# A change to a kernel

A Trainium2 kernel in raw Bass for eight cores. Each change is traced through the code before it is run; then its result is given, and at the end why.

## The inputs

From the reference program:

~~~python
kernel_name = 'mk_seq_preln_d1_jaxref_1024_676e24'
def setup_inputs(seed: int = 0):
    np.random.seed(seed)
    _w = jnp.asarray
    def _L0_attn_setup():
        import jax, jax.numpy as jnp
        import numpy as np
        key = jax.random.key(seed)
        k1, k2, k3 = jax.random.split(key, 3)
        B, S, D, N = (2, 2048, 1024, 16)
        H = D // N
        x = jax.random.normal(k1, (B, S, D), dtype=jnp.float32)
        W_qkv = jax.random.normal(k2, (N, D, 3 * H), dtype=jnp.float32) / np.sqrt(D).astype(np.float32)
        W_out = jax.random.normal(k3, (N, H, D), dtype=jnp.float32) / np.sqrt(D).astype(np.float32)
        return {'x': x, 'W_qkv': W_qkv, 'W_out': W_out}
    _L0_attn_in = _L0_attn_setup()
    def _L0_ffn_setup():
        import jax, jax.numpy as jnp
        import numpy as np
        B, S, D = (4, 2048, 1024)
        N_EXPERTS, EXPERT_SIZE = (16, 256)
        WIDTH = N_EXPERTS * EXPERT_SIZE
        key = jax.random.key(seed)
        k_x, k_w1, k_w2, k_g = jax.random.split(key, 4)
        x = jax.random.normal(k_x, (B, S, D), dtype=jnp.float32)
        w1 = jax.random.normal(k_w1, (D, WIDTH), dtype=jnp.float32) / np.sqrt(D).astype(np.float32)
        b1 = jnp.zeros((WIDTH,), dtype=jnp.float32)
        w2 = jax.random.normal(k_w2, (WIDTH, D), dtype=jnp.float32) / np.sqrt(WIDTH).astype(np.float32)
        b2 = jnp.zeros((D,), dtype=jnp.float32)
        return {'x': x, 'w1': w1, 'b1': b1, 'w2': w2, 'b2': b2}
    _L0_ffn_in = _L0_ffn_setup()
    _d = {
        "L0_attn_x": _L0_attn_in["x"],
        "L0_attn_W_qkv": _L0_attn_in["W_qkv"],
        "L0_attn_W_out": _L0_attn_in["W_out"],
        "L0_ffn_w1": _L0_ffn_in["w1"],
        "L0_ffn_b1": _L0_ffn_in["b1"],
        "L0_ffn_w2": _L0_ffn_in["w2"],
        "L0_ffn_b2": _L0_ffn_in["b2"],
    }
    _x0 = _d["L0_attn_x"]
    _d["L0_attn_x"] = jax.random.normal(jax.random.fold_in(jax.random.key(seed), 1), (8, 2048, 1024), dtype=_x0.dtype)
    del _x0
    return _d
~~~

## The kernel

This version passes the check below. Lines that stand in the diff are not repeated here, as marked.

~~~python
import numpy as np
from contextlib import ExitStack
import concourse.bass as bass
import concourse.mybir as mybir
from concourse.bass_utils import run_bass_kernel_spmd
F32 = mybir.dt.float32
BF16 = mybir.dt.bfloat16
AF = mybir.ActivationFunctionType
ALU = mybir.AluOpType
AP = bass.AP
S = 2048
D = 1024
NH = 16
HD = 64
NPAIR = NH // 2
TC = 16
DC = 8
W1N = 4096
NWW = 32
TF = 512
NG = S // TF
EPS = 1e-5
# ... lines 23 to 60 stand in the diff
    w2_d = nc.dram_tensor("w2", [W1N, D], F32, kind="ExternalInput")
    b2_d = nc.dram_tensor("b2", [1, D], F32, kind="ExternalInput")
    identf_d = nc.dram_tensor("identf", [128, 128], F32, kind="ExternalInput")
    maskd_d = nc.dram_tensor("maskd", [128, 128], F32, kind="ExternalInput")
    y_d = nc.dram_tensor("y", [S, D], F32, kind="ExternalOutput")
    w1b_d = nc.dram_tensor("w1b", [8, 128, DC * 512], BF16, kind="Internal")
    w2b_d = nc.dram_tensor("w2b", [128, NWW * D], BF16, kind="Internal")
    with ExitStack() as ctx:
        def sb(name, shape, dt):
            return ctx.enter_context(nc.sbuf_tensor(name, shape, dt))
        def sem(name):
            return ctx.enter_context(nc.semaphore(name))
        x_sb = sb("x_sb", [128, TC, D], F32)
        lnf_sb = sb("lnf_sb", [128, DC, S], BF16)
        wstage = sb("wstage", [128, 8, 1024], BF16)
        identb = sb("identb_sb", [128, 128], BF16)
        maskd = sb("maskd_sb", [128, 128], BF16)
# ... lines 78 to 100 stand in the diff
        lnf2_sb = sb("lnf2_sb", [128, 2, DC, TF], BF16)
        arena = ctx.enter_context(nc.psum_tensor([128, 8, 512], F32))
        AR = 8 * 512
        def bankap(b, n=512, row0=0, rows=128):
            return AP(arena, row0 * AR + b * 512, [[AR, rows], [1, n]])
        def w2ap(ww, col):
            if ww < 16:
                return AP(lnf_sb, ww * D + col, [[16 * D, 128], [1, 512]])
            return AP(w2hi_sb, (ww - 16) * D + col, [[16 * D, 128], [1, 512]])
        def slotap(s, dims):
            return AP(wstage, s * 1024, [[8 * 1024, 128]] + dims)
        x_in = [sem(f"x_in{i}") for i in range(4)]
# ... lines 113 to 119 stand in the diff
        b2_in, y_out = sem("b2_in"), sem("y_out")
        pe_wb, pe_tp, pe_v, pe_qk = sem("pe_wb"), sem("pe_tp"), sem("pe_v"), sem("pe_qk")
        pe_s, pe_pv = sem("pe_s"), sem("pe_pv")
        pe_f1, pe_f2 = sem("pe_f1"), sem("pe_f2")
        act_sd, act_lnf, act_v = sem("act_sd"), sem("act_lnf"), sem("act_v")
# ... lines 125 to 133 stand in the diff
                    e.wait_ge(x_in[q - 1], 16)
                e.dma_start(
                    AP(x_sb, q * 4 * D, [[TC * D, 128], [D, 4], [1, D]]),
                    AP(x_d, q * 4 * 128 * D, [[D, 128], [128 * D, 4], [1, D]]),
                ).then_inc(x_in[q], 16)
            e.dma_start(b1c_sb[:, :], b1_d.ap()).then_inc(b1_in, 16)
            def w1_load(n):
                e.dma_start(
                    slotap(4 * (n % 2), [[1, DC * 512]]),
                    AP(w1b_d, (n % 8) * 128 * DC * 512, [[DC * 512, 128], [1, DC * 512]]),
                ).then_inc(w1b_in[n % 2], 16)
            e.wait_ge(w1_cast, 16 * 8)
            for n in range(2):
                e.wait_ge(pe_qk, 48 + 16 * n)
                w1_load(n)
# ... lines 149 to 155 stand in the diff
                    AP(w2b_d, i * 8 * D, [[NWW * D, 128], [1, 8 * D]]),
                ).then_inc(w2b_in[i], 16)
            for g in range(NG):
                for n in range(8 * g + 2, min(8 * g + 10, 8 * NG)):
                    e.wait_ge(pe_f1, 4 * (n - 2) + 4)
                    w1_load(n)
                for i in range(8 * g, 8 * g + 8):
                    e.wait_ge(dve_y, i + 1)
                    e.dma_start(
                        AP(y_d, (i // 2) * 128 * D + 512 * (i % 2), [[D, 128], [1, 512]]),
                        x_sb[:, i // 2, 512 * (i % 2):512 * (i % 2) + 512],
                    ).then_inc(y_out, 16)
            e.wait_ge(b1_in, 16)
            for i in range(4):
                e.wait_ge(x_in[i], 16)
                e.wait_ge(w2b_in[i], 16)
            for i in range(2):
                e.wait_ge(w1b_in[i], 16 * 16)
            e.wait_ge(y_out, 16 * 8 * NG)
        def gpsimd(e):
            e.dma_start(identb[:, :], identf_d.ap()).then_inc(cst_in, 16)
            e.dma_start(maskd[:, :], maskd_d.ap()).then_inc(mask_in, 16)
            for k in range(4):
                if k == 0:
                    e.wait_ge(x_in[0], 16)
                e.dma_start(
                    slotap(2 * k, [[1024, 2], [1, 1024]]),
                    AP(wout_d, k * 256 * D, [[D, 128], [128 * D, 2], [1, D]]),
                ).then_inc(wout_in[k], 16)
# ... lines 185 to 215 stand in the diff
                e.tensor_add(x_sb[:, c, :], x_sb[:, c, :], WB_sb[:, :]).then_inc(pool_b2)
            e.wait_ge(cst_in, 16)
            e.wait_ge(mask_in, 16)
            e.wait_ge(w1_cast, 16 * 8)
            e.wait_ge(w2_cast, 16 * 8)
            for i in range(4):
# ... lines 222 to 227 stand in the diff
                for dc in range(DC):
                    mm = e.matmul(
                        AP(arena, bank * 512 + dc * 128, [[AR, 128], [1, 128]]),
                        lntm_sb[:, buf, dc * 128:(dc + 1) * 128], identb[:, :],
                        start=True, stop=True, skip_group_check=True)
# ... lines 233 to 240 stand in the diff
                    e.wait_ge(act_v, c - 1)
                for h in range(2):
                    for dc in range(DC):
                        if c == 0 and h == 0:
                            e.wait_ge(wv_in[dc], 16)
                        mm = e.matmul(
                            bankap(4 + 2 * (c % 2) + h),
                            lnf_sb[:, dc, c * 128:(c + 1) * 128],
                            wstage[:, dc, h * 512:(h + 1) * 512],
# ... lines 250 to 280 stand in the diff
                            AP(arena, (bank + h) * 512 + off, [[AR, 128], [1, 128]]),
# ... lines 282 to 299 stand in the diff
            for kc in range(DC):
                if kc % 2 == 0:
                    e.wait_ge(wout_in[kc // 2], 16)
                for h in range(2):
                    mm = e.matmul(
                        bankap(6 + h), ones_sb[:, 0:128],
                        wstage[:, kc, h * 512:(h + 1) * 512],
                        start=(kc == 0), stop=(kc == DC - 1), skip_group_check=True)
                if kc % 2 == 1:
                    mm.then_inc(pe_wb)
            e.wait_ge(cst_in, 16)
            for c in range(TC):
                e.wait_ge(dve_ln, c + 1)
                if c >= 2:
                    e.wait_ge(act_lnf, c - 1)
                transposes(c % 4, 2 * (c % 2))
                if c >= 2:
                    v_chunk(c - 2)
# ... lines 318 to 346 stand in the diff
                if t >= 2:
                    e.wait_ge(act_lnf, TC + t - 1)
                transposes(t, 4 + 2 * (t % 2))
            for g in range(NG):
                e.wait_ge(act_lnf, TC + 4 * g + 4)
                for ww in range(NWW):
                    n = NWW * g + ww
                    if ww % 4 == 0:
                        e.wait_ge(w1b_in[(n // 4) % 2], 16 * (n // 8 + 1))
                    if n >= 4:
                        e.wait_ge(dve_h1, n - 3)
                    for dc in range(DC):
                        mm = e.matmul(
                            bankap(ww % 4, TF),
                            AP(wstage, 4 * ((n // 4) % 2) * 1024 + dc * 512 + (ww % 4) * 128,
                               [[8 * 1024, 128], [1, 128]]),
                            lnf2_sb[:, g % 2, dc, :],
                            start=(dc == 0), stop=(dc == DC - 1), skip_group_check=True)
                    mm.then_inc(pe_f1)
                    if g + 1 < NG and ww in (16, 18, 20, 22):
                        t = (ww - 16) // 2
                        e.wait_ge(dve_ln, TC + 4 * (g + 1) + t + 1)
                        if t > 0:
                            e.wait_ge(act_lnf, TC + 4 * (g + 1) + t)
                        transposes(t, 4)
                for i in range(8 * g, 8 * g + 8):
                    c2, dh = (i // 2) % 4, i % 2
                    if i >= 2:
                        e.wait_ge(dve_y, i - 1)
                    for ww in range(NWW):
                        if i == 0 and ww % 8 == 0:
                            e.wait_ge(w2b_in[ww // 8], 16)
                        if i == 8 * g and ww >= 28:
                            e.wait_ge(dve_h1, NWW * g + ww + 1)
                        mm = e.matmul(
                            bankap(6 + dh), h1_sb[:, ww, 128 * c2:128 * c2 + 128],
                            w2ap(ww, 512 * dh),
                            start=(ww == 0), stop=(ww == NWW - 1), skip_group_check=True)
                    mm.then_inc(pe_f2)
        def scalar(e):
            def std(k, i0):
                e.wait_ge(dve_st, 4 * k + 4)
                e.activation(
                    AP(rsd_sb, i0 * 2, [[32, 128], [2, 4]]),
                    AP(bag_sb, i0 * 2 + 1, [[32, 128], [2, 4]]),
                    AF.Sqrt, bias=cst_sb[:, 0:1]).then_inc(act_sd)
            def lnf_evict(idx, dst, bank):
                e.wait_ge(pe_tp, idx + 1)
                e.activation(
                    dst, AP(arena, bank * 512, [[AR, 128], [128, 8], [1, 128]]),
                    AF.Identity).then_inc(act_lnf)
# ... lines 398 to 405 stand in the diff
            for c in range(TC):
                if c % 4 == 0 and c < 12:
                    std(c // 4 + 1, c + 4)
                lnf_evict(c, lnf_sb[:, :, c * 128:c * 128 + 128], 2 * (c % 2))
                if c >= 2:
# ... lines 411 to 441 stand in the diff
                    lnf_evict(
                        TC + 4 * g + t, lnf2_sb[:, g % 2, :, t * 128:t * 128 + 128],
                        4 + 2 * (t % 2) if g == 0 else 4)
        def vector(e):
            def stats(src, idx):
                pb = idx % 2
                e.drain()
                e.bn_stats(bst_sb[:, pb, 0:6], x_sb[:, src, 0:512])
                e.bn_stats(bst_sb[:, pb, 6:12], x_sb[:, src, 512:1024])
                e.drain()
                e.bn_aggr(bag_sb[:, idx, :], bst_sb[:, pb, :]).then_inc(dve_st)
            def rstd(k, i0):
                e.drain()
                e.wait_ge(act_sd, k + 1)
                e.reciprocal(
                    AP(rsd_sb, i0 * 2 + 1, [[32, 128], [2, 4]]),
                    AP(rsd_sb, i0 * 2, [[32, 128], [2, 4]])).then_inc(dve_rstd)
            def normalize(k, src, idx, buf, used):
                if used > 0:
                    e.wait_ge(pe_tp, used)
                e.drain()
                e.wait_ge(dve_rstd, k + 1)
                e.tensor_scalar(
                    lntm_sb[:, buf, :], x_sb[:, src, :],
# ... lines 466 to 504 stand in the diff
                    for c in range(4 * q, 4 * q + 4):
                        stats(c, c)
                    rstd(q, 4 * q)
                if q > 0:
                    for c in range(4 * q - 4, 4 * q):
# ... lines 510 to 548 stand in the diff
            for t in range(4):
                normalize(4, t, t, t, TC)
            e.wait_ge(b1_in, 16)
            for g in range(NG):
                i0 = 4 * ((g + 1) % 2)
                for ww in range(NWW):
                    e.wait_ge(pe_f1, NWW * g + ww + 1)
                    e.tensor_scalar(
                        h1_sb[:, ww, :], bankap(ww % 4, TF), b1c_sb[:, ww:ww + 1], 0.0,
                        op0=ALU.add, op1=ALU.max).then_inc(dve_h1)
                    if g + 1 < NG:
                        if ww in (1, 3, 5, 7):
                            t = ww // 2
                            stats(4 * (g + 1) + t, i0 + t)
                        if ww == 9:
                            rstd(5 + g, i0)
                        if ww in (11, 12, 13, 14):
                            t = ww - 11
                            normalize(5 + g, 4 * (g + 1) + t, i0 + t, t, TC + 4 * g + 4)
                for i in range(8 * g, 8 * g + 8):
                    c, dh = i // 2, i % 2
                    e.wait_ge(pe_f2, i + 1)
                    if dh == 0:
                        e.wait_ge(pool_b2, c + 1)
                    e.tensor_add(
                        x_sb[:, c, 512 * dh:512 * dh + 512], bankap(6 + dh),
                        x_sb[:, c, 512 * dh:512 * dh + 512]).then_inc(dve_y)
        with nc.Block() as block:
            block.sync(sync)
            block.gpsimd(gpsimd)
            block.tensor(tensor)
            block.vector(vector)
            block.scalar(scalar)
    return nc
def kernel(L0_attn_x, L0_attn_W_qkv, L0_attn_W_out, L0_ffn_w1, L0_ffn_b1,
# ... lines 584 to 589 stand in the diff
    w2 = np.ascontiguousarray(np.asarray(L0_ffn_w2, dtype=np.float32))
    b2 = np.ascontiguousarray(np.asarray(L0_ffn_b2, dtype=np.float32)).reshape(1, -1)
    identf = np.eye(128, dtype=np.float32)
    maskd = np.triu(np.full((128, 128), NEG, dtype=np.float32), 1)
    nc = build_program()
    in_maps = []
# ... lines 596 to 602 stand in the diff
    out = np.stack([np.asarray(r["y"]) for r in res.results], axis=0)
    return out
~~~

## The check

Each version is built for the chip and then run in the instruction-level simulator with its race detector on. The run must end, and the outputs must be finite and agree with the reference within bounds. A version can fail by a data race, a semaphore race, a deadlock, NaN or inf, wrong values, a read of memory that it has not written, or a refusal by the build. The simulator fills memory that was never written with NaN and refuses most reads of bytes that still belong to an earlier tile.

## Change 1, to the kernel above

~~~diff
--- before.py
+++ after.py
@@ -23,38 +23,21 @@
 NEG = -1e10
 STEPS = [(qb, j) for qb in range(4) for j in range(4 * qb + 4)]
 NST = len(STEPS)
-SCORE_BANK = (2, 6, 0)
-def pair_order(last):
-    front = []
-    si = kk = rc = 0
-    while si < NST:
-        if not last and rc in (11, 20, 29, 38):
-            front.append(("qk", kk, 2))
-            kk += 2
-        else:
-            front.append(("score", si, rc % 3))
-            si += 1
-        rc += 1
-    r = nse = npv = 0
-    while npv < NST:
-        if r < len(front) and nse - npv < 3:
-            yield front[r]
-            nse += front[r][0] == "score"
-            r += 1
-        else:
-            yield ("pv", npv, 0)
-            qb, j = STEPS[npv]
-            if j == 4 * qb + 3:
-                yield ("epilogue", qb, 0)
-            npv += 1
-def step_cols(si):
+NSTEP = NPAIR * NST
+FILL = [8 if j == 0 else 0 if j == 4 * qb + 3 else 1 for qb, j in STEPS]
+def step_cols(n):
+    pair, si = divmod(n, NST)
     qb, j = STEPS[si]
     qlo = max(128 * j, 512 * qb)
-    return qb, j, qlo, 512 * (qb + 1) - qlo, qlo - 512 * qb
+    return pair, qb, j, qlo, 512 * (qb + 1) - qlo, qlo - 512 * qb
+def is_last(n):
+    qb, j = STEPS[n % NST]
+    return j == 4 * qb + 3
 def build_program():
     nc = bass.Bass("TRN2", target_bir_lowering=False)
     x_d = nc.dram_tensor("x", [S, D], F32, kind="ExternalInput")
-    wqkv_d = nc.dram_tensor("wqkv", [NH, D, 3 * HD], F32, kind="ExternalInput")
+    wqk_d = nc.dram_tensor("wqk", [NPAIR, 128, DC * 256], F32, kind="ExternalInput")
+    wv_d = nc.dram_tensor("wv", [128, DC * D], F32, kind="ExternalInput")
     wout_d = nc.dram_tensor("wout", [NH, HD, D], F32, kind="ExternalInput")
     w1_d = nc.dram_tensor("w1", [D, W1N], F32, kind="ExternalInput")
     b1_d = nc.dram_tensor("b1", [128, NWW], F32, kind="ExternalInput")
@@ -78,23 +61,23 @@
         b1c_sb = sb("b1c_sb", [128, NWW], F32)
         ones_sb = sb("ones_sb", [128, 128], BF16)
         WB_sb = sb("WB_sb", [128, D], F32)
-        lntm_sb = sb("lntm_sb", [128, 4, D], BF16)
+        WBp_sb = sb("WBp_sb", [128, NPAIR, HD], F32)
+        with nc.sbuf_tensor("lntm_sb", [128, 4, D], BF16) as lntm_sb:
+            pass
+        osc_sb = sb("osc_sb", [128, 2, 1024], F32)
         bst_sb = sb("bst_sb", [128, 2, 12], F32)
         bag_sb = sb("bag_sb", [128, 16, 2], F32)
         rsd_sb = sb("rsd_sb", [128, 16, 2], F32)
-        cst_sb = sb("cst_sb", [128, 3], F32)
+        cst_sb = sb("cst_sb", [128, 1], F32)
         actx = ExitStack()
         def asb(name, shape, dt):
             return actx.enter_context(nc.sbuf_tensor(name, shape, dt))
-        v_all = asb("v_all", [128, TC, 1024], BF16)
-        vaug_h = asb("vaug_h", [128, 2, TC * 128], BF16)
+        v_all = asb("v_all", [128, TC, NPAIR, 192], BF16)
         qpair = asb("qpair", [128, 2, S], BF16)
         kpair = asb("kpair", [128, 2, S], BF16)
         p_sb = asb("p_sb", [128, 3, 1024], BF16)
-        rec_sb = asb("rec_sb", [64, 1024], F32)
-        oscr_sb = asb("oscr_sb", [128, 1024], F32)
-        onorm_sb = asb("onorm_sb", [64, 2, S], BF16)
-        tmp_sb = asb("tmp_sb", [128, TC, 64], BF16)
+        rec_sb = asb("rec_sb", [128, 512], F32)
+        t_sb = asb("t_sb", [128, TC, 128], BF16)
         actx.close()
         w2hi_sb = sb("w2hi_sb", [128, 16, D], BF16)
         h1_sb = sb("h1_sb", [128, NWW, TF], BF16)
@@ -113,7 +96,7 @@
         cst_in, mask_in, b1_in = sem("cst_in"), sem("mask_in"), sem("b1_in")
         wout_in = [sem(f"wout_in{i}") for i in range(4)]
         wv_in = [sem(f"wv_in{i}") for i in range(8)]
-        wqk_in = [sem(f"wqk_in{i}") for i in range(8)]
+        wqk_in = [sem(f"wqk_in{i}") for i in range(4)]
         w1_cast, w2_cast = sem("w1_cast"), sem("w2_cast")
         w1b_in = [sem(f"w1b_in{i}") for i in range(2)]
         w2b_in = [sem(f"w2b_in{i}") for i in range(4)]
@@ -125,9 +108,9 @@
         act_p, act_rec = sem("act_p"), sem("act_rec")
         dve_init, dve_wb, dve_st = sem("dve_init"), sem("dve_wb"), sem("dve_st")
         dve_rstd, dve_ln, dve_qk = sem("dve_rstd"), sem("dve_ln"), sem("dve_qk")
-        dve_vaug, dve_oc, dve_on = sem("dve_vaug"), sem("dve_oc"), sem("dve_on")
-        dve_perm, dve_h1, dve_y = sem("dve_perm"), sem("dve_h1"), sem("dve_y")
-        pool_b2 = sem("pool_b2")
+        dve_oc, dve_t = sem("dve_oc"), sem("dve_t")
+        dve_h1, dve_y = sem("dve_h1"), sem("dve_y")
+        pool_b2, pool_ones = sem("pool_b2"), sem("pool_ones")
         def sync(e):
             for q in range(4):
                 if q > 0:
@@ -149,7 +132,7 @@
             e.wait_ge(w2_cast, 16 * 8)
             for i in range(4):
                 if i == 2:
-                    e.wait_ge(dve_vaug, 2 * NPAIR)
+                    e.wait_ge(pe_pv, NSTEP)
                 buf = lnf_sb if i < 2 else w2hi_sb
                 e.dma_start(
                     AP(buf, (i % 2) * 8 * D, [[16 * D, 128], [1, 8 * D]]),
@@ -185,31 +168,32 @@
             for dc in range(DC):
                 e.wait_ge(pe_wb, dc // 2 + 1)
                 e.dma_start(
-                    slotap(dc, [[64, NH], [1, HD]]),
-                    AP(wqkv_d, dc * 128 * 192 + 128,
-                       [[192, 128], [D * 192, NH], [1, HD]]),
+                    slotap(dc, [[1, D]]), AP(wv_d, dc * D, [[DC * D, 128], [1, D]])
                 ).then_inc(wv_in[dc], 16)
-            for n in range(NH):
-                if n < 8:
+            e.memset(
+                AP(v_all, 64, [[TC * NPAIR * 192, 128], [192, TC * NPAIR], [1, 64]]), 1.0
+            ).then_inc(pool_ones)
+            e.wait_ge(dve_wb, 1)
+            e.dma_start(WB_sb[:, :], AP(b2_d, 0, [[0, 128], [1, D]])).then_inc(b2_in, 16)
+            for n in range(NPAIR):
+                if n == 0:
                     e.wait_ge(pe_v, TC)
-                else:
-                    e.wait_ge(pe_qk, 4 * (n - 8) + 4)
+                if n >= 4:
+                    e.wait_ge(pe_qk, 8 * (n - 4) + 8)
                 e.dma_start(
-                    slotap(n % 8, [[128, DC], [1, 128]]),
-                    AP(wqkv_d, n * D * 192, [[192, 128], [128 * 192, DC], [1, 128]]),
-                ).then_inc(wqk_in[n % 8], 16)
-                if n >= 8:
-                    k = n - 8
-                    e.dma_start(
-                        AP(w1b_d, k * 128 * DC * 512, [[DC * 512, 128], [512, DC], [1, 512]]),
-                        AP(w1_d, 512 * k, [[W1N, 128], [128 * W1N, DC], [1, 512]]),
-                    ).then_inc(w1_cast, 16)
-                    e.dma_start(
-                        AP(w2b_d, 4 * k * D, [[NWW * D, 128], [D, 4], [1, D]]),
-                        AP(w2_d, 4 * k * 128 * D, [[D, 128], [128 * D, 4], [1, D]]),
-                    ).then_inc(w2_cast, 16)
-            e.wait_ge(dve_perm, 4 * NPAIR)
-            e.dma_start(WB_sb[:, :], AP(b2_d, 0, [[0, 128], [1, D]])).then_inc(b2_in, 16)
+                    slotap(2 * (n % 4), [[1, DC * 256]]),
+                    AP(wqk_d, n * 128 * DC * 256, [[DC * 256, 128], [1, DC * 256]]),
+                ).then_inc(wqk_in[n % 4], 16)
+                if n >= 4:
+                    for k in range(2 * n - 8, 2 * n - 6):
+                        e.dma_start(
+                            AP(w1b_d, k * 128 * DC * 512, [[DC * 512, 128], [512, DC], [1, 512]]),
+                            AP(w1_d, 512 * k, [[W1N, 128], [128 * W1N, DC], [1, 512]]),
+                        ).then_inc(w1_cast, 16)
+                        e.dma_start(
+                            AP(w2b_d, 4 * k * D, [[NWW * D, 128], [D, 4], [1, D]]),
+                            AP(w2_d, 4 * k * 128 * D, [[D, 128], [128 * D, 4], [1, D]]),
+                        ).then_inc(w2_cast, 16)
             e.wait_ge(b2_in, 16)
             for c in range(TC):
                 e.wait_ge(dve_ln, TC + c + 1)
@@ -222,6 +206,7 @@
                 e.wait_ge(wout_in[i], 16)
             for i in range(8):
                 e.wait_ge(wv_in[i], 16)
+            for i in range(4):
                 e.wait_ge(wqk_in[i], 32)
         def tensor(e):
             def transposes(buf, bank):
@@ -233,8 +218,6 @@
                 mm.then_inc(pe_tp)
             def v_chunk(c):
                 e.wait_ge(act_lnf, c + 1)
-                if c == 0:
-                    e.wait_ge(dve_init, 3)
                 if c == 1:
                     e.wait_ge(dve_wb, 1)
                 if c >= 2:
@@ -250,31 +233,34 @@
                             start=(dc == 0), stop=(dc == DC - 1),
                             skip_group_check=True)
                 mm.then_inc(pe_v)
-            def qk_chunk(pair, ch):
-                n, g = 2 * pair + ch // 4, ch % 4
-                if g == 0:
-                    e.wait_ge(wqk_in[n % 8], 16 * (n // 8 + 1))
-                done = 8 * pair + ch
-                if done >= 2:
+            def qk(pair, m):
+                ch, dc = divmod(m, DC)
+                g, isk, done = ch // 2, ch % 2, 8 * pair + ch
+                if m == 0:
+                    e.wait_ge(wqk_in[pair % 4], 16 * (pair // 4 + 1))
+                if dc == 0 and done >= 2:
                     e.wait_ge(dve_qk, done - 1)
-                for dc in range(DC):
-                    mm = e.matmul(
-                        bankap(g % 2), wstage[:, n % 8, dc * 128:(dc + 1) * 128],
-                        lnf_sb[:, dc, g * 512:(g + 1) * 512],
-                        start=(dc == 0), stop=(dc == DC - 1), skip_group_check=True)
-                mm.then_inc(pe_qk)
-            def score(pair, si, bank):
-                _, j, qlo, w, off = step_cols(si)
-                pr = pair % 2
-                diag = qlo == 128 * j
+                mm = e.matmul(
+                    bankap(6 + isk),
+                    AP(wstage, (pair % 4) * 2048 + dc * 256 + isk * 128,
+                       [[8 * 1024, 128], [1, 128]]),
+                    lnf_sb[:, dc, g * 512:(g + 1) * 512],
+                    start=(dc == 0), stop=(dc == DC - 1), skip_group_check=True)
+                if dc == DC - 1:
+                    mm.then_inc(pe_qk)
+            def score(n):
+                pair, qb, j, qlo, w, off = step_cols(n)
+                pr, bank = pair % 2, 2 * (n % 2)
+                if n % NST == 0:
+                    e.wait_ge(dve_qk, 8 * pair + 8)
                 for h in range(2):
                     mm = e.matmul(
                         AP(arena, (bank + h) * 512 + off, [[AR, 128], [1, w]]),
                         kpair[h * 64:(h + 1) * 64, pr, j * 128:(j + 1) * 128],
                         qpair[h * 64:(h + 1) * 64, pr, qlo:qlo + w],
                         start=True, stop=True, skip_group_check=True)
-                if diag:
-                    if pair == 0 and si == 0:
+                if qlo == 128 * j:
+                    if n == 0:
                         e.wait_ge(mask_in, 16)
                     for h in range(2):
                         mm = e.matmul(
@@ -282,18 +268,13 @@
                             maskd[:, :], identb[:, :],
                             start=False, stop=True, skip_group_check=True)
                 mm.then_inc(pe_s)
-            def pv(pair, si):
-                qb, j, _, w, off = step_cols(si)
-                e.wait_ge(act_p, pair * NST + si + 1)
-                if j == 0:
-                    if 4 * pair + qb > 0:
-                        e.wait_ge(dve_oc, 2 * (4 * pair + qb))
-                    e.wait_ge(dve_vaug, 2 * pair + 2)
+            def pv(n):
+                pair, qb, j, _, w, off = step_cols(n)
                 for h in range(2):
                     mm = e.matmul(
                         AP(arena, (4 + h) * 512 + off, [[AR, 128], [1, w]]),
-                        vaug_h[:, h, j * 128:(j + 1) * 128],
-                        AP(p_sb, (si % 3) * 1024 + h * 512, [[3 * 1024, 128], [1, w]]),
+                        v_all[:, j, pair, 64 * h:64 * h + 128],
+                        AP(p_sb, (n % 3) * 1024 + h * 512, [[3 * 1024, 128], [1, w]]),
                         start=(j == 0), stop=(j == 4 * qb + 3), skip_group_check=True)
                 mm.then_inc(pe_pv)
             e.wait_ge(dve_init, 1)
@@ -318,29 +299,28 @@
             v_chunk(TC - 2)
             v_chunk(TC - 1)
             e.wait_ge(act_lnf, TC)
-            for ch in range(8):
-                qk_chunk(0, ch)
             e.wait_ge(act_v, TC)
-            for pair in range(NPAIR):
-                if pair == 0:
-                    free = [None, None, (dve_qk, 8)]
-                for kind, i, reg in pair_order(pair == NPAIR - 1):
-                    if kind == "score":
-                        if free[reg] is not None:
-                            e.wait_ge(*free[reg])
-                        if i == 0:
-                            e.wait_ge(dve_qk, 8 * pair + 8)
-                        score(pair, i, SCORE_BANK[reg])
-                        free[reg] = (act_p, pair * NST + i + 1)
-                    elif kind == "qk":
-                        if free[reg] is not None:
-                            e.wait_ge(*free[reg])
-                        qk_chunk(pair + 1, i)
-                        qk_chunk(pair + 1, i + 1)
-                        free[reg] = (dve_qk, 8 * pair + 8 + i + 2)
-                    elif kind == "pv":
-                        pv(pair, i)
-            e.wait_ge(act_p, NPAIR * NST)
+            for m in range(64):
+                qk(0, m)
+            score(0)
+            score(1)
+            e.wait_ge(pool_ones, 1)
+            for n in range(NSTEP):
+                pair, qb, j, _, _, _ = step_cols(n)
+                m = sum(FILL[:n % NST])
+                fill = range(m, m + FILL[n % NST]) if pair + 1 < NPAIR else ()
+                e.wait_ge(act_p, n + 1)
+                if n + 2 < NSTEP:
+                    score(n + 2)
+                if j == 0:
+                    for m in fill:
+                        qk(pair + 1, m)
+                    if n > 0:
+                        e.wait_ge(dve_oc, 2 * (4 * pair + qb))
+                pv(n)
+                if j > 0:
+                    for m in fill:
+                        qk(pair + 1, m)
             e.wait_ge(dve_oc, 8 * NPAIR)
             for t in range(4):
                 e.wait_ge(dve_ln, TC + t + 1)
@@ -398,8 +378,10 @@
             def v_evict(c):
                 e.wait_ge(pe_v, c + 1)
                 e.activation(
-                    v_all[:, c, 0:1024],
-                    AP(arena, (4 + 2 * (c % 2)) * 512, [[AR, 128], [1, 1024]]),
+                    AP(v_all, c * NPAIR * 192,
+                       [[TC * NPAIR * 192, 128], [192, NPAIR], [128, 2], [1, HD]]),
+                    AP(arena, (4 + 2 * (c % 2)) * 512,
+                       [[AR, 128], [128, NPAIR], [64, 2], [1, HD]]),
                     AF.Identity).then_inc(act_v)
             e.wait_ge(dve_init, 2)
             std(0, 0)
@@ -411,31 +393,28 @@
                     v_evict(c - 2)
             v_evict(TC - 2)
             v_evict(TC - 1)
-            for pair in range(NPAIR):
-                for kind, i, reg in pair_order(pair == NPAIR - 1):
-                    if kind == "score":
-                        _, _, _, w, off = step_cols(i)
-                        n = pair * NST + i
-                        e.wait_ge(pe_s, n + 1)
-                        if n >= 3:
-                            e.wait_ge(pe_pv, n - 2)
-                        e.activation(
-                            AP(p_sb, (i % 3) * 1024, [[3 * 1024, 128], [512, 2], [1, w]]),
-                            AP(arena, SCORE_BANK[reg] * 512 + off,
-                               [[AR, 128], [512, 2], [1, w]]),
-                            AF.Exp, scale=cst_sb[:, 1:2]).then_inc(act_p)
-                    elif kind == "epilogue":
-                        ep = 4 * pair + i
-                        e.wait_ge(dve_oc, 2 * ep + 2)
-                        if ep >= 1:
-                            e.wait_ge(dve_on, 2 * ep)
-                        e.activation(
-                            rec_sb[0:64, :], AP(oscr_sb, 64 * 1024, [[1024, 64], [1, 1024]]),
-                            AF.Ln)
-                        e.drain()
-                        e.activation(
-                            rec_sb[0:64, :], rec_sb[0:64, :],
-                            AF.Exp, scale=cst_sb[0:64, 2:3]).then_inc(act_rec)
+            def reciprocal(ep):
+                e.wait_ge(dve_oc, 2 * ep + 2)
+                if ep >= 1:
+                    e.wait_ge(dve_t, ep)
+                e.activation(rec_sb[0:64, :], osc_sb[64:128, ep % 2, 0:512], AF.Ln)
+                e.activation(rec_sb[64:128, :], osc_sb[0:64, ep % 2, 512:1024], AF.Ln)
+                e.drain()
+                e.activation(rec_sb[:, :], rec_sb[:, :], AF.Exp, scale=-1.0).then_inc(act_rec)
+            ep = 0
+            for n in range(NSTEP):
+                _, _, _, _, w, off = step_cols(n)
+                e.wait_ge(pe_s, n + 1)
+                if n >= 3:
+                    e.wait_ge(pe_pv, n - 2)
+                e.activation(
+                    AP(p_sb, (n % 3) * 1024, [[3 * 1024, 128], [512, 2], [1, w]]),
+                    AP(arena, 2 * (n % 2) * 512 + off, [[AR, 128], [512, 2], [1, w]]),
+                    AF.Exp, scale=0.125).then_inc(act_p)
+                if n >= 3 and is_last(n - 3):
+                    reciprocal(ep)
+                    ep += 1
+            reciprocal(ep)
             for g in range(NG):
                 std(4 + g, 4 * (g % 2))
                 for t in range(4):
@@ -466,39 +445,51 @@
                     bag_sb[:, idx, 0:1], rsd_sb[:, idx, 1:2],
                     op0=ALU.subtract, op1=ALU.mult).then_inc(dve_ln)
             def qk_evict(pair, ch):
-                hx, g, pr = ch // 4, ch % 4, pair % 2
+                dst = kpair if ch % 2 else qpair
+                g = ch // 2
                 e.wait_ge(pe_qk, 8 * pair + ch + 1)
                 e.tensor_copy(
-                    qpair[hx * 64:(hx + 1) * 64, pr, g * 512:(g + 1) * 512],
-                    bankap(g % 2, 512, 0, 64))
-                e.tensor_copy(
-                    kpair[hx * 64:(hx + 1) * 64, pr, g * 512:(g + 1) * 512],
-                    bankap(g % 2, 512, 64, 64)).then_inc(dve_qk)
-            def permute(pair):
-                for hx in range(2):
-                    n = 2 * pair + hx
-                    for h2 in range(2):
-                        lo, hi = h2 * 64, (h2 + 1) * 64
-                        e.drain()
+                    dst[:, pair % 2, g * 512:(g + 1) * 512], bankap(6 + ch % 2)
+                ).then_inc(dve_qk)
+            def o_copy(n):
+                pair, qb, _, _, _, _ = step_cols(n)
+                ep = 4 * pair + qb
+                e.wait_ge(pe_pv, n + 1)
+                for h in range(2):
+                    e.tensor_copy(
+                        osc_sb[:, ep % 2, h * 512:(h + 1) * 512], bankap(4 + h)
+                    ).then_inc(dve_oc)
+            def o_finish(ep):
+                pair, qb = divmod(ep, 4)
+                e.wait_ge(act_rec, ep + 1)
+                e.tensor_mul(
+                    AP(rec_sb, 0, [[512, 128], [32, 16], [1, 32]]),
+                    AP(rec_sb, 0, [[512, 128], [32, 16], [1, 32]]),
+                    AP(WBp_sb, pair * HD + 16 * qb, [[NPAIR * HD, 128], [1, 16], [0, 32]]))
+                e.drain()
+                for h in range(2):
+                    for par in range(2):
                         e.tensor_mul(
-                            tmp_sb[lo:hi, :, :],
-                            AP(onorm_sb, hx * S + h2, [[2 * S, 64], [2, TC], [32, 64]]),
-                            AP(WB_sb, 64 * n, [[D, 64], [0, TC], [1, 64]]))
-                        e.drain()
-                        e.tensor_add(
-                            x_sb[lo:hi, :, 64 * n:64 * n + 64],
-                            x_sb[lo:hi, :, 64 * n:64 * n + 64],
-                            tmp_sb[lo:hi, :, :]).then_inc(dve_perm)
+                            AP(t_sb, par * 64 * TC * 128 + h * 64 + 16 * qb,
+                               [[TC * 128, 64], [128, TC], [1, 16]]),
+                            AP(osc_sb, h * 64 * 2048 + (ep % 2) * 1024 + h * 512 + par,
+                               [[2048, 64], [2, TC], [32, 16]]),
+                            AP(rec_sb, h * 64 * 512 + par, [[512, 64], [2, TC], [32, 16]]))
+                e.drain()
+                xs = AP(x_sb, 128 * pair + 16 * qb, [[TC * D, 128], [D, TC], [64, 2], [1, 16]])
+                e.tensor_add(
+                    xs, xs,
+                    AP(t_sb, 16 * qb, [[TC * 128, 128], [128, TC], [64, 2], [1, 16]]),
+                ).then_inc(dve_t)
             e.memset(ones_sb[:, :], 1.0).then_inc(dve_init)
-            e.memset(cst_sb[:, 0:1], EPS)
-            e.memset(cst_sb[:, 1:2], 0.125)
-            e.memset(cst_sb[:, 2:3], -1.0).then_inc(dve_init)
-            e.memset(
-                AP(vaug_h, 64, [[2 * TC * 128, 128], [TC * 128, 2], [128, TC], [1, 64]]),
-                1.0).then_inc(dve_init)
+            e.memset(cst_sb[:, 0:1], EPS).then_inc(dve_init)
             e.wait_ge(pe_wb, 4)
             e.tensor_copy(
-                WB_sb[:, :], AP(arena, 6 * 512, [[AR, 128], [1, 1024]])).then_inc(dve_wb)
+                WBp_sb[0:64, :, :], AP(arena, 6 * 512, [[AR, 64], [128, NPAIR], [1, HD]]))
+            e.tensor_copy(
+                WBp_sb[64:128, :, :],
+                AP(arena, 64 * AR + 6 * 512 + 64, [[AR, 64], [128, NPAIR], [1, HD]])
+            ).then_inc(dve_wb)
             for q in range(5):
                 if q < 4:
                     e.wait_ge(x_in[q], 16)
@@ -510,39 +501,19 @@
                         normalize(q - 1, c, c, c % 4, c - 3)
             for ch in range(8):
                 qk_evict(0, ch)
-            for pair in range(NPAIR):
-                if pair == 0:
-                    e.wait_ge(act_v, TC)
-                else:
-                    e.wait_ge(pe_pv, NST * pair)
-                for hx in range(2):
-                    e.drain()
-                    e.tensor_copy(
-                        AP(vaug_h, hx * TC * 128, [[2 * TC * 128, 128], [128, TC], [1, 64]]),
-                        AP(v_all, 64 * (2 * pair + hx), [[TC * 1024, 128], [1024, TC], [1, 64]]),
-                    ).then_inc(dve_vaug)
-                if pair > 0:
-                    permute(pair - 1)
-                for kind, i, reg in pair_order(pair == NPAIR - 1):
-                    if kind == "qk":
-                        qk_evict(pair + 1, i)
-                        qk_evict(pair + 1, i + 1)
-                    elif kind == "epilogue":
-                        ep = 4 * pair + i
-                        e.wait_ge(pe_pv, NST * pair + 2 * (i + 1) * (i + 2))
-                        for h in range(2):
-                            e.drain()
-                            e.tensor_copy(
-                                AP(oscr_sb, h * 512, [[1024, 128], [1, 512]]),
-                                bankap(4 + h)).then_inc(dve_oc)
-                        e.drain()
-                        e.wait_ge(act_rec, ep + 1)
-                        for h in range(2):
-                            e.tensor_mul(
-                                AP(onorm_sb, h * S + i * 512, [[2 * S, 64], [1, 512]]),
-                                AP(oscr_sb, h * 512, [[1024, 64], [1, 512]]),
-                                rec_sb[0:64, h * 512:(h + 1) * 512]).then_inc(dve_on)
-            permute(NPAIR - 1)
+            ep = 0
+            for n in range(NSTEP):
+                pair, si = divmod(n, NST)
+                if n >= 4 and is_last(n - 4):
+                    o_finish(ep)
+                    ep += 1
+                if pair + 1 < NPAIR:
+                    for ch in range(sum(FILL[:si]) // DC, sum(FILL[:si + 1]) // DC):
+                        qk_evict(pair + 1, ch)
+                if is_last(n):
+                    o_copy(n)
+            e.drain()
+            o_finish(ep)
             for t in range(4):
                 stats(t, t)
             rstd(4, 0)
@@ -584,6 +555,12 @@
            L0_ffn_w2, L0_ffn_b2):
     x = np.ascontiguousarray(np.asarray(L0_attn_x, dtype=np.float32))
     wqkv = np.ascontiguousarray(np.asarray(L0_attn_W_qkv, dtype=np.float32))
+    wqk = np.ascontiguousarray(
+        wqkv[:, :, :128].reshape(NPAIR, 2, DC, 128, 2, HD).transpose(0, 3, 2, 4, 1, 5)
+    ).reshape(NPAIR, 128, DC * 256)
+    wv = np.ascontiguousarray(
+        wqkv[:, :, 128:].reshape(NH, DC, 128, HD).transpose(2, 1, 0, 3)
+    ).reshape(128, DC * D)
     wout = np.ascontiguousarray(np.asarray(L0_attn_W_out, dtype=np.float32))
     w1 = np.ascontiguousarray(np.asarray(L0_ffn_w1, dtype=np.float32))
     b1 = np.ascontiguousarray(np.asarray(L0_ffn_b1, dtype=np.float32).reshape(NWW, 128).T)
@@ -596,7 +573,7 @@
     for b in range(8):
         in_maps.append({
             "x": np.ascontiguousarray(x[b]),
-            "wqkv": wqkv, "wout": wout, "w1": w1, "b1": b1,
+            "wqk": wqk, "wv": wv, "wout": wout, "w1": w1, "b1": b1,
             "w2": w2, "b2": b2, "identf": identf, "maskd": maskd,
         })
     res = run_bass_kernel_spmd(nc, in_maps, core_ids=list(range(8)))
~~~

### Trace

1. Hunks in order.
- Schedule constants: `SCORE_BANK` and `pair_order` go; `FILL`, `NSTEP`, a flat `step_cols(n)` and `is_last` come.
- DRAM inputs: `wqk` and `wv` replace `wqkv`.
- SBUF: `WBp_sb` is new, `lntm_sb` is released at once so that `osc_sb` takes its place, `v_all` is 192 wide, `rec_sb` and `t_sb` are reshaped.
- Semaphores: four `wqk_in`; `dve_t` and `pool_ones` are new; `dve_vaug`, `dve_on` and `dve_perm` go.
- sync: the gate for `w2hi_sb` becomes `pe_pv`.
- gpsimd: contiguous weight loads, a ones memset, an earlier b2 load.
- tensor: `qk`, `score`, `pv` and a flat loop.
- scalar: new `v_evict`, `reciprocal` and loop.
- vector: `qk_evict`, `o_copy`, `o_finish` and loop.
- host: packing of `wqk` and `wv`.

2. Space. x_sb 65536, lnf_sb 32768, wstage 16384, identb/maskd/b1c/ones 896, WB 4096, WBp 2048, lntm or osc 8192, small tiles 96+128+128+4. That is 130276. The attention region is 49152+8192+8192+6144+2048+4096 = 77824; the later one is 32768+32768+16384 = 81920. The total is 212196, and about 212224 if the 4-byte tile is padded to 32. The Trainium skill's SBUF page gives roughly 208 KiB usable, 212992 bytes. It fits.

3. Does `osc_sb` over `lntm_sb` collide? Each is 8192 bytes. The first `o_copy` waits for `pe_pv`, after all sixteen LN1 transposes in PE order. LN2 `normalize` follows the last `o_finish`, which waited for `act_rec`, so ACT has read osc; `normalize` drains first. Ordered.

4. Does the late region collide? `w2hi_sb` lies in the first 32768 bytes of `v_all`, and its load waits `pe_pv >= NSTEP`. `h1_sb` covers the rest of v_all, qpair and kpair, and is written only after `pe_f1`. `lnf2_sb` covers p_sb, rec_sb and t_sb; ACT writes it after LN2 transposes, which follow DVE's last use. Loads into `lnf_sb` come after `w1_load(1)` waited `pe_qk` 64. Each overlap has its wait.

5. Weight layout and slots. wqk is packed as pair, p, dc, isk, h, hd, and `dc * 256 + isk * 128` reads it so. wv is p, dc, head, hd. Load n=4 waits `pe_qk >= 8`, when pair 0 is finished with slots 0 and 1. Casts run k=0,1 at n=4 up to k=6,7 at n=7: eight in all, which matches 16*8. `w1_load(0)` waits 48, so pairs 4 and 5 are done. Consistent.

6. V and the ones. The Pool memset writes columns 64..127 of each 192; `v_evict` writes 0..63 and 128..191, disjoint. PE waits `pool_ones` and `act_v`. For h=0 the PV output has O on partitions 0..63 and sums on 64..127; for h=1 they swap. `reciprocal` reads sums from `osc_sb[64:128, ..., 0:512]` and `osc_sb[0:64, ..., 512:1024]`, as required.

7. Epilogue math. `o_finish` takes query 32d+2c+par for output row half par, chunk c, column d, and 16*qb offsets that d. `WBp_sb` holds the even head on the low half and the odd head on the high half. Both SBUF inputs of each product start at partition h*64. The final add has three free dimensions, within the three-3-D layout. Drains separate product, product and add. For osc reuse, with a four-step block `o_finish(ep-1)` runs just before `o_copy(ep)` at the same n. Values and hazards close.

8. PSUM banks. Scores use 0..1 and 2..3 by `2 * (n % 2)`, PV 4..5, qk 6..7. `score(n + 2)` follows `act_p >= n + 1`, so its banks are free. qk chunk `done` waits `dve_qk >= done - 1`, so the same bank's earlier chunk has been copied. No two engines meet in a bank.

9. First trips of the PE loop. `qk(0, m)` for 64 matmuls gives `pe_qk` 8, and DVE raises `dve_qk` to 8. `score(0)` waits `dve_qk >= 8`: met. At n=0 `FILL` is 8, so m=0..7 of pair 1 are issued. At n=4, m=10..17; m=16 starts chunk 2 and waits `dve_qk >= 9`. DVE evicted chunk 0 of pair 1 at n=0. Then `dve_oc >= 2` follows `o_copy(3)`. `o_finish(0)` at n=7 needs ACT's reciprocal after exp 6, whose score is issued at PE n=4. These advance.

10. Middle trips, counting FILL. For qb=0: 8+1+1+0 = 10. For qb=1: 8+6+0 = 14. For qb=2: 8+10+0 = 18. For qb=3: 8+14+0 = 22. The total is 64, so a pair's projection does finish inside the previous pair. The last non-zero entry is si=38 (qb=3, j=14); si=39 has 0.

11. Is that early enough for the look-ahead of two? At n=38, `m = sum(FILL[:38])` = 10+14+18+8+13 = 63, and `fill` is range(63, 64). The order in the body is `e.wait_ge(act_p, n + 1)`, `score(n + 2)`, then, as j=14 > 0, `pv(n)` and only afterwards `qk(pair + 1, m)`.

12. `score(40)` has n % NST == 0 and pair 1, so it runs `e.wait_ge(dve_qk, 8 * pair + 8)`, which is 16. Who supplies the sixteenth? Only `qk_evict(1, 7)`, which waits `pe_qk >= 16`. That increment hangs on matmul m=63 of pair 1, the one behind `score(40)` on the same PE queue. With m=0..62 issued, seven chunks are complete: `pe_qk` is 15 and `dve_qk` can reach at most 15.

13. Can anything else lift either count? DVE at si=38 takes ch in range(63//8, 64//8), that is ch=7, and waits for `pe_qk` 16. Nothing else increments `pe_qk` or `dve_qk`. PE waits for DVE, and DVE for a PE instruction placed later. The reordering window of the Trainium skill pulls only LDWEIGHTS ahead; matmuls keep program order, so it cannot free this.

14. Weighing. The riskiest aliasing, osc over lntm, is closed by `act_rec` and PE order. The circular wait at n=38 needs no particular timing and is reached on pair 0 of every schedule. The traced steps before it show no race or bad value. The forecast is a run that stops with PE at `dve_qk >= 16` and DVE at `pe_qk >= 16`.

Verdict before the run: it deadlocks (chance of passing: 2 in 100).

### Result

The version deadlocked.

~~~text
DeadlockException: Deadlock detected!
simulate(): machine quiescent with 5 timeline(s) still parked — deadlock:
  Core 0: PE waits for DVE, DVE waits for PE.
  Core 0: PE is stuck at I-1167 (EventSemaphore, just before kernel.py:257): dve_qk (Sem151) is 15 and must be >= 16. DVE I-5914 (TensorCopy, kernel.py:451) would add 1, but comes 1 instruction after I-5913, where DVE is stuck; 48 more instructions would add to it.
  Core 0: DVE is stuck at I-5913 (EventSemaphore, just before kernel.py:451): pe_qk (Sem136) is 15 and must be >= 16. PE I-1174 (Matmult, kernel.py:243) would add 1, but comes 7 instructions after I-1167, where PE is stuck; 48 more instructions would add to it.
  Core 0: ACT is stuck at I-7062 (EventSemaphore, just before kernel.py:410): pe_s (Sem137) is 40 and must be >= 41. PE I-1171 (Matmult, kernel.py:266) would add 1, but comes 4 instructions after I-1167, where PE is stuck; 279 more instructions would add to it.
  Core 0: SP is stuck at I-55 (EventSemaphore, just before kernel.py:124): w1_cast (Sem123) is 32 and must be >= 128. PL I-243 (DMACopy, kernel.py:189) would add 16, but comes 2 instructions after I-241, where PL is stuck; 5 more instructions would add to it.
  Core 0: PL is stuck at I-241 (EventSemaphore, just before kernel.py:183): pe_qk (Sem136) is 15 and must be >= 16. PE I-1174 (Matmult, kernel.py:243) would add 1, but comes 7 instructions after I-1167, where PE is stuck; 48 more instructions would add to it.
~~~

## Trying a fix

Steps 11 to 13 found it: PE I-1167 holds `score(40)` at `dve_qk` 15 of 16, while DVE I-5913 needs `pe_qk` 16 from the later PE I-1174. `FILL` must therefore spend its 64 by si=37; both engines derive their schedules from it.

~~~diff
--- before.py
+++ after.py
@@ -25,5 +25,5 @@
 NST = len(STEPS)
 NSTEP = NPAIR * NST
-FILL = [8 if j == 0 else 0 if j == 4 * qb + 3 else 1 for qb, j in STEPS]
+FILL = [8 + (qb == 0) if j == 0 else 0 if j in (4 * qb + 3, 14) else 1 for qb, j in STEPS]
 def step_cols(n):
     pair, si = divmod(n, NST)
~~~

The blocks now hold 11, 14, 18 and 21 matmuls, still 64, and matmul 63 goes out at si=37, before `score(40)`. DVE evicts chunk 7 at si=37. The extra m=8 at si=0 needs only the previous pair's evictions, and m=32 at si=12 needs chunk 2, complete at si=9. The remaining risk is a race or wrong value in the epilogue or late overlays that the early stop hid. Chance of passing: 85 in 100.

The patched version passed the check.

The run confirms that the wait closes and that no race or wrong value was hidden behind it; the patched version was not run on a chip. The patch cures the fault. It gives up the filler at si=38 and puts a ninth matmul before the first `pv`. "`FILL` must therefore spend its 64 by si=37" is too strong: issuing the boundary's `score(n + 2)` after that trip's `qk(pair + 1, m)` would also put matmul 63 first.

## Why change 1 failed

The rule is in the code: a wait must not precede, on its own queue, the instruction it depends on. The Trainium skill's TensorE page lets only LDWEIGHTS move ahead while matmuls keep program order, so a chip would hang too. Before the change, `pair_order` listed every `qk` item of the next pair within the current pair, and that pair's `score(pair, 0, ...)` came only in the following `for pair` trip, so no look-ahead crossed the boundary.

The trace in hindsight. The forecast was right, and step 12 decided it. Steps 10 and 11 hold on recount: 10+14+18+22 = 64 and `sum(FILL[:38])` = 63.

Step 7 is false in one detail: "Both SBUF inputs of each product start at partition h*64". That holds for the four products in the loop; the `rec_sb` by `WBp_sb` product starts both inputs at partition 0, which is still one quadrant.

The patched version clears the doubts over `osc_sb`, the late region and the banks for the simulator only.

To carry over. When a software pipeline issues the next block's first step ahead of the filler work that produces its inputs, compare the look-ahead distance with the position of the last filler on the same queue, and count the semaphore at the exact trip where the block boundary is crossed.
